# A change to a kernel

A Trainium2 kernel in raw Bass. Each change is traced through the code before it is run; then its result is given, and at the end why.

## The inputs

From the reference program:

~~~python
kernel_name = 'mk_audio_tower_d1_tok_audfeat512_r4_8bbcc0'
~~~

The reference program's inputs, by name, type and shape:

~~~text
x: float32 [8, 750, 128]
L0_tok_WQ: float32 [3, 128, 128]
L0_tok_WK: float32 [3, 128, 128]
L0_tok_WV: float32 [3, 128, 128]
L0_tok_BQ: float32 [128]
L0_tok_BK: float32 [128]
L0_tok_BV: float32 [128]
L0_attn_expand: float32 [128, 544]
L0_attn_project: float32 [256, 128]
L0_attn_position_bias_mult: float32 []
L0_ffn_router_w: float32 [64, 128]
L0_ffn_w1: float32 [512, 128]
L0_ffn_b1: float32 [512]
L0_ffn_w2: float32 [128, 512]
L0_ffn_b2: float32 [128]
~~~

## The kernel

This version passes the check below. Parts that the changes do not touch are left out, as marked.

~~~python
from contextlib import ExitStack
import concourse.bass as bass
from concourse import mybir
F32 = mybir.dt.float32
BF16 = mybir.dt.bfloat16
U32 = mybir.dt.uint32
ALU = mybir.AluOpType
ACT = mybir.ActivationFunctionType
AX = mybir.AxisListType
P = 128
B, LX = 8, 750
TAPS = 3
L = LX - TAPS + 1
NT = -(-L // P)
LP = NT * P
REST = L - (NT - 1) * P
HALF = L // 2
NH, DH = 8, 16
GH = 4
NG = NH // GH
KS = 6 * DH
# ... lines 22 to 28 stand in the diff
QUARTERS = 2 * NG
QT = NT // 2
QL = QT * P
QW = (QL, L - QL)
Q_PART = (0, 0, 0, 1, 1, 2)
K_PART = (0, 1, 2, 0, 1, 0)
def rows(t):
    return P if t < NT - 1 else REST
def plain_wait(eng, sem, value):
    eng.wait_ge(sem, value)
def token_attention(nc, ctx, hall, ahead, x, wq, wk, wv, bq, bk, bv):
    def sb(name, shape, dt):
        return ctx.enter_context(nc.sbuf_tensor(name, shape, dt))
    def psum(name, shape, dt):
        return ctx.enter_context(nc.psum_tensor(name, shape, dt))
    def sem(name):
        return ctx.enter_context(nc.semaphore(name))
    w_sb = {n: sb("w_" + n, [P, TAPS, P], F32) for n in "qkv"}
    b_col = {n: sb("b_" + n, [P, 1], F32) for n in "qk"}
    bv_row = sb("bv_row", [P, P], F32)
    ident = sb("ident", [P, P], F32)
    ident_bf = sb("ident_bf", [P, P], BF16)
    warm = sb("warm", [P, 1], F32)
    warm_in = sb("warm_in", [P, 512], BF16)
    xT = sb("xT", [P, 2, LX + 2], F32)
    qk_z = sb("qk_z", [P, 2, L], F32)
    qk_e = sb("qk_e", [P, 2, L], F32)
    parts = {n: sb("parts_" + n, [P, 3, LP], BF16) for n in "qk"}
    q_rep = sb("q_rep", [KM, 2, 2, NH, QL], BF16)
    k_rep = sb("k_rep", [KM, 2, NH, LP], BF16)
    v_z = sb("v_z", [P, NT * P], F32)
    v_e = sb("v_e", [P, NT * P], F32)
    v_hat = sb("v_hat", [P, 2, NT * NH, 32], F32)
    probs = sb("probs", [P, RING, QL], F32)
    out_T = sb("out_T", [P, NG, LP], F32)
    inv_sum = sb("inv_sum", [P, 2, 4 * GH], F32)
    neg_max = sb("neg_max", [P, 2, NH * NT], F32)
    neg_both = sb("neg_both", [P, GH * QT], F32)
    max_parts = sb("max_parts", [P, P], BF16)
    max_T = sb("max_T", [2 * GH * QT, P], BF16)
    ps_a = psum("ps_a", [P, 6, 512], F32)
    ps_pv = psum("ps_pv", [P, 512], F32)
    ps_misc = psum("ps_misc", [P, 512], F32)
    warm_set = sem("a_warm_set")
    loaded = {n: sem("a_loaded_" + n) for n in "qkv"}
    ident_steps = sem("a_ident_steps")
    ident_set = sem("a_ident_set")
    ones_set = sem("a_ones_set")
    v_padded = sem("a_v_padded")
    padded = sem("a_padded")
    x_loaded = [sem(f"a_x_loaded{u}") for u in range(2)]
    p_exp = sem("p_exp")
    p_neg = sem("p_neg")
    p_hi = sem("p_hi")
    p_res = sem("p_res")
    p_mid = sem("p_mid")
    p_split = sem("p_split")
    conv_full = sem("a_conv_full")
    z_copied = sem("a_z_copied")
    z_exped = sem("a_z_exped")
    z_negd = sem("a_z_negd")
    qk_elu = sem("a_qk_elu")
    part_1 = sem("a_part_1")
    qk_resid = sem("a_qk_resid")
    part_2 = sem("a_part_2")
    qk_split = sem("a_qk_split")
    v_ready = sem("a_v_ready")
    q_rep_done = [sem(f"a_q_rep_done{u}") for u in range(2)]
    k_rep_done = [sem(f"a_k_rep_done{g}") for g in range(NG)]
    sc_full = sem("b_sc_full")
    sc_max = sem("b_sc_max")
    mx_both = sem("b_mx_both")
    mx_hi = sem("b_mx_hi")
    mx_split = sem("b_mx_split")
    mx_turned = sem("b_mx_turned")
    mx_copied = sem("b_mx_copied")
    mx_rows = sem("b_mx_rows")
    st_full = sem("c_st_full")
    p_ready = sem("c_p_ready")
    pv_done = sem("c_pv_done")
    pv_copied = sem("c_pv_copied")
    o_turned = sem("c_o_turned")
    o_inv = sem("c_o_inv")
    o_done = sem("c_o_done")
    block = ctx.enter_context(nc.Block())
    PADDED = 6
    def passed(n, which):
        return 4 * n - 2 + ("q", "k", "v0", "v1").index(which) + 1
    def bank_of(n, i):
        if n == 0:
            return ps_a[:, i, :] if i < 5 else ps_pv
        return ps_a[:, 5, :] if (n, i) == (1, 1) else ps_misc
    REP = TERMS * 16
    def replicate_q(eng, n, u, t):
        eng.dma_start(q_rep[DH * t:DH * (t + 1), n % 2, u, :, :],
                      parts["q"][:, Q_PART[t], QL * u:QL * (u + 1)]).then_inc(q_rep_done[u], 16)
    def replicate_k(eng, n, g, t):
        eng.dma_start(k_rep[DH * t:DH * (t + 1), n % 2, GH * g:GH * (g + 1), :],
                      parts["k"][GH * DH * g:GH * DH * (g + 1), K_PART[t], :]).then_inc(k_rep_done[g], 16)
    def probs_step(it, s):
        cb, cs = (it, s - LAG) if s >= LAG else (it - 1, s + STEPS - LAG)
# ... lines 130 to 135 stand in the diff
    def _(sp):
        def load_x(n):
            sp.dma_start(xT[:, n % 2, 0:LX], x[n, :, :]).then_inc(x_loaded[n % 2], 16)
        def load_w(n, w):
            sp.dma_start(w_sb[n][:, :, :], w).then_inc(loaded[n], 16)
        load_w("q", wq)
        load_x(0)
        sp.dma_start(b_col["q"][:, :], bq.rearrange("(c o) -> c o", o=1)).then_inc(loaded["q"], 16)
        ahead["load_mult"](sp)
        load_w("k", wk)
        sp.dma_start(b_col["k"][:, :], bk.rearrange("(c o) -> c o", o=1)).then_inc(loaded["k"], 16)
        load_w("v", wv)
        sp.dma_start(bv_row[:, :], bass.AP(tensor=bv.tensor, offset=0, ap=[[0, P], [1, P]])).then_inc(loaded["v"], 16)
        load_x(1)
        sp.wait_ge(padded, PADDED)
        for t, j in sorted(enumerate(Q_PART), key=lambda tj: tj[1]):
            sp.wait_ge((p_hi, p_mid, p_split)[j], 2)
            replicate_q(sp, 0, 0, t)
        for t in range(TERMS):
            replicate_q(sp, 0, 1, t)
        sp.wait_ge(p_split, 4)
        for t in range(TERMS):
            replicate_k(sp, 0, 1, t)
        def replicate_all_q(n):
            sp.wait_ge(qk_split, 2 * (n - 1) + 1)
            for u in range(2):
                if n > 1:
                    sp.wait_ge(p_ready, (n - 2) * 96 + 72 + 24 * u)
                for t in range(TERMS):
                    replicate_q(sp, n, u, t)
        def replicate_all_k(n):
            sp.wait_ge(qk_split, 2 * (n - 1) + 2)
            for g in range(NG):
                for t in range(TERMS):
                    replicate_k(sp, n, g, t)
        def maxima_rows(mb, k):
            g, u = k // 2, k % 2
            sp.wait_ge(mx_copied, mb * QUARTERS + k + 1)
            sp.dma_start(q_rep[KS:KM, mb % 2, u, GH * g:GH * g + GH, :], max_T[:, :]).then_inc(mx_rows, 16)
        for it in range(B):
            n = it + 1
            if it > 0:
                maxima_rows(it - 1, 3)
            maxima_rows(it, 0)
            if n < B:
                replicate_all_q(n)
            maxima_rows(it, 1)
            if n + 1 < B:
                sp.wait_ge(conv_full, CONVS * it + CONVS)
                load_x(n + 1)
            if n < B:
                replicate_all_k(n)
            maxima_rows(it, 2)
            if it == B - 1:
                ahead["load"](sp)
        maxima_rows(B - 1, 3)
    @block.gpsimd
    def _(pool):
        pool.memset(ident[:, :], 0.0).then_inc(ident_steps, 1)
        pool.wait_ge(ident_steps, 1)
        pool.affine_select(out=ident[:, :], in_=ident[:, :], compare_op=ALU.not_equal, fill=1.0, base=0,
                           pattern=[[-1, P]], channel_multiplier=1).then_inc(ident_steps, 1)
        pool.wait_ge(ident_steps, 2)
        pool.tensor_copy(ident_bf[:, :], ident[:, :]).then_inc(ident_set, 1)
        pool.wait_ge(ident_set, 1)
        def first_third(i):
            w, cols = i // 2, slice(HALF * (i % 2), HALF * (i % 2) + HALF)
            pool.wait_ge(p_mid, i + 1)
            pool.tensor_tensor(parts["qk"[w]][:, 2, cols], qk_e[:, w, cols], parts["qk"[w]][:, 1, cols], ALU.subtract).then_inc(p_split, 1)
        ahead["distances"](pool)
        for i in range(4):
            first_third(i)
        pool.wait_ge(p_split, 4)
        pool.memset(k_rep[KS:KM, :, :, :], 1.0).then_inc(ones_set, 1)
        pool.wait_ge(ones_set, 1)
        ahead["start_scales"](pool)
        def negative(n, which):
            t = {"q": qk_e[:, 0, :], "k": qk_e[:, 1, :], "v0": v_e[:, 0:4 * P], "v1": v_e[:, 4 * P:NT * P]}[which]
            pool.wait_ge(z_exped, passed(n, which))
            pool.tensor_scalar(t, t, 1.0, -1.0, ALU.min, ALU.add).then_inc(z_negd, 1)
# ... lines 216 to 241 left out
    def _(act):
        act.wait_ge(ident_set, 1)
        act.activation(warm[:, :], ident[:, 0:1], ACT.Exp)
        def first_exp(i):
# ... lines 246 to 249 left out
            act.activation(qk_e[:, w, cols], bank_of(0, i)[:, 0:HALF], ACT.Exp, bias=b_col["qk"[w]][:, 0:1]).then_inc(p_exp, 1)
# ... lines 251 to 258 left out
        def exp_qk(n, w):
# ... lines 260 to 262 left out
                act.wait_ge(qk_split, 2 * (n - 2) + i + 1)
            else:
                act.wait_ge(p_split, 2 * i + 2)
            act.activation(qk_e[:, i, :], qk_z[:, i, :], ACT.Exp).then_inc(z_exped, 1)
        def exp_v(n, r):
            t = slice(4 * r * P, (4, NT)[r] * P)
            act.wait_ge(z_copied, CONVS * n + 5 + r)
            if n > 0:
                act.wait_ge(v_ready, 2 * (n - 1) + r + 1)
            act.activation(v_e[:, t], v_z[:, t], ACT.Exp).then_inc(z_exped, 1)
        def high_part(n, w):
            i = "qk".index(w)
            act.wait_ge(qk_elu, 2 * (n - 1) + i + 1)
            for done in (q_rep_done if w == "q" else k_rep_done):
                act.wait_ge(done, REP * n)
            act.copy(parts[w][:, 0, 0:L], qk_z[:, i, :]).then_inc(part_1, 1)
        def middle_part(n, w):
            i = "qk".index(w)
            act.wait_ge(qk_resid, 2 * (n - 1) + i + 1)
            act.copy(parts[w][:, 1, 0:L], qk_e[:, i, :]).then_inc(part_2, 1)
        def maxima_turned(mb, k):
            m = mb * QUARTERS + k
            act.wait_ge(mx_turned, m + 1)
            if m > 0:
                act.wait_ge(mx_rows, 16 * m)
            act.copy(max_T[:, :], ps_misc[0:2 * GH * QT, 0:P // 2].bitcast(BF16)).then_inc(mx_copied, 1)
        def copy_output(cb, i):
            act.wait_ge(pv_done, cb * STEPS + NT * i + NT)
            u = i % 2
            act.copy(out_T[:, i // 2, QL * u:QL * u + QW[u]], ps_pv[:, 0:QW[u]]).then_inc(pv_copied, 1)
        def between(it, s):
            n = it + 1
            if s == 0 and it > 0:
                maxima_turned(it - 1, 3)
            if s in (6, 12, 18) and it < B:
                maxima_turned(it, s // 6 - 1)
            for cb in (it - 1, it):
                i = (s + (it - cb) * STEPS - LAG - 2 - (NT - 1)) / NT
                if 0 <= cb < B and i in range(4):
                    copy_output(cb, int(i))
            if n < B:
                if s == 6:
                    middle_part(n, "q")
                if s == 11:
                    exp_v(n, 0)
                if s == 13:
                    exp_v(n, 1)
        def after(it, s):
            n = it + 1
            if n < B:
                if s == 0:
                    exp_qk(n, "q")
                if s == 4:
                    high_part(n, "q")
                if s == 6:
                    exp_qk(n, "k")
                if s == 10:
                    high_part(n, "k")
                if s == 11:
                    middle_part(n, "k")
        ahead["bias_exp"](act, 0)
        first_exp(0)
        first_high(0)
        for i in range(1, 4):
            first_exp(i)
            first_middle(i - 1)
            first_high(i)
        first_middle(3)
        act.wait_ge(padded, PADDED)
        for t, j in sorted(enumerate(K_PART), key=lambda tj: tj[1]):
            act.wait_ge((p_hi, p_mid, p_split)[j], 4)
            replicate_k(act, 0, 0, t)
        exp_v(0, 0)
        exp_v(0, 1)
        ahead["bias_exp"](act, 1)
        for it in range(B + 1):
            for s in range(STEPS):
                c = probs_step(it, s)
                for j in range(GH):
                    if c and (it < B or j % 2 == 0):
# ... lines 343 to 355 stand in the diff
                after(it, s)
    @block.vector
    def _(dve):
        dve.memset(warm_in[:, :], 0.0625).then_inc(warm_set, 1)
        for n in "qk":
            dve.memset(parts[n][:, :, L:LP], 0.0).then_inc(padded, 1)
        dve.memset(out_T[:, :, L:LP], 1.0).then_inc(padded, 1)
        dve.memset(neg_max[:, :, :], 0.0).then_inc(padded, 1)
        dve.memset(max_parts[:, :], 0.0).then_inc(padded, 1)
        dve.memset(v_hat[:, :, :, DH:32], 0.0).then_inc(padded, 1)
        dve.wait_ge(padded, PADDED)
        dve.memset(v_hat[:, :, :, DH:DH + 1], 1.0).then_inc(v_padded, 1)
        def first_elu(i):
            w, cols = i // 2, slice(HALF * (i % 2), HALF * (i % 2) + HALF)
            dve.wait_ge(p_exp, i + 1)
            dve.tensor_scalar(qk_e[:, w, cols], qk_e[:, w, cols], 1.0, -1.0, ALU.min, ALU.add).then_inc(p_neg, 1)
            dve.wait_ge(p_neg, i + 1)
            dve.scalar_tensor_tensor(qk_z[:, w, cols], bank_of(0, i)[:, 0:HALF], b_col["qk"[w]][:, 0:1], qk_e[:, w, cols],
                                     ALU.add, ALU.max).then_inc(z_copied, 1)
        def first_residue(i):
            w, cols = i // 2, slice(HALF * (i % 2), HALF * (i % 2) + HALF)
            dve.wait_ge(p_hi, i + 1)
            dve.tensor_tensor(qk_e[:, w, cols], qk_z[:, w, cols], parts["qk"[w]][:, 0, cols], ALU.subtract).then_inc(p_res, 1)
        def copy_qk(n, i):
            w, cols = i // 2, slice(HALF * (i % 2), HALF * (i % 2) + HALF)
            dve.wait_ge(conv_full, CONVS * n + i + 1)
            if i % 2 == 0 and n > 1:
                dve.wait_ge(qk_resid, 2 * (n - 2) + w + 1)
            dve.tensor_scalar(qk_z[:, w, cols], bank_of(n, i)[:, 0:HALF], b_col["qk"[w]][:, 0:1], None, ALU.add).then_inc(z_copied, 1)
        def copy_v(n, r):
            t, nt = slice(4 * r * P, (4, NT)[r] * P), (4, 2)[r]
            if n == 0 and r == 0:
                dve.wait_ge(loaded["v"], 32)
            dve.wait_ge(conv_full, CONVS * n + 5 + r)
            dve.tensor_tensor(v_z[:, t].rearrange("p (n d) -> p n d", d=P),
                              bank_of(n, 4 + r)[:, 0:nt * P].rearrange("p (n d) -> p n d", d=P),
                              bv_row[:, :].unsqueeze(1).broadcast_to([P, nt, P]), ALU.add).then_inc(z_copied, 1)
        def elu_qk(n, w):
            i = "qk".index(w)
            dve.wait_ge(z_negd, passed(n, w))
            dve.tensor_tensor(qk_z[:, i, :], qk_z[:, i, :], qk_e[:, i, :], ALU.max).then_inc(qk_elu, 1)
        def elu_v(n, r):
            t, nt = slice(4 * r * P, (4, NT)[r] * P), (4, 2)[r]
            dve.wait_ge(z_negd, passed(n, f"v{r}"))
            if n > 1:
                dve.wait_ge(pv_done, (n - 1) * STEPS)
            dve.tensor_tensor(v_hat[:, n % 2, 4 * r * NH:(4 * r + nt) * NH, 0:DH],
                              v_z[:, t].rearrange("p (n d) -> p n d", d=DH),
                              v_e[:, t].rearrange("p (n d) -> p n d", d=DH), ALU.max).then_inc(v_ready, 1)
        def outputs(cb, g, r):
            nt, k = (4, 2)[r], cb * 4 + 2 * g + r + 1
            dve.wait_ge(o_turned, k)
            o = ps_misc[:, 0:nt * P].rearrange("p (n d) -> p n d", d=32)
            dve.reciprocal(inv_sum[:, r, 0:nt * GH], o[:, :, DH]).then_inc(o_inv, 1)
            dve.wait_ge(o_inv, k)
            h = hall[:, cb * LP + 4 * r * P:cb * LP + (4 * r + nt) * P].rearrange("p (t c) -> p t c", c=P)
            dve.tensor_tensor(h[:, :, GH * DH * g:GH * DH * (g + 1)].rearrange("p t (n d) -> p t n d", d=DH),
                              o[:, :, 0:DH].rearrange("p (t n) d -> p t n d", t=nt),
                              inv_sum[:, r, 0:nt * GH].rearrange("p (t n) -> p t n", t=nt).unsqueeze(3).broadcast_to([P, nt, GH, DH]),
                              ALU.mult).then_inc(o_done, 1)
        def maxima(mb, k):
            m, w = mb * QUARTERS + k, GH * QT
            dve.wait_ge(sc_max, mb * 72 + 18 * k + 18)
            if m > 0:
                dve.wait_ge(mx_turned, m)
            dve.tensor_tensor(neg_both[:, :], neg_max[:, 0, w * k:w * k + w], neg_max[:, 1, w * k:w * k + w], ALU.min).then_inc(mx_both, 1)
            dve.wait_ge(mx_both, m + 1)
            dve.tensor_copy(max_parts[:, 0:w], neg_both[:, :]).then_inc(mx_hi, 1)
            dve.wait_ge(mx_hi, m + 1)
            dve.tensor_tensor(max_parts[:, w:2 * w], neg_both[:, :], max_parts[:, 0:w], ALU.subtract).then_inc(mx_split, 1)
        def row_max(it, s, c):
            g, t, j = s // 12, s % 12 // 2, s % 2 * 2
            col = ((2 * g + t // QT) * GH + j) * QT + t % QT
            dve.wait_ge(sc_full, it * 72 + 3 * s + c + 1)
            if c < 2:
                col += c * QT
                dve.tensor_reduce(neg_max[0:rows(t), 0, col:col + 1], ps_a[0:rows(t), c, :], AX.X, ALU.max, negate=True).then_inc(sc_max, 1)
            else:
                dve.tensor_reduce(neg_max[0:rows(t), 1, col:col + QT + 1:QT],
                                  ps_a[0:rows(t), 2, 0:2 * (L - 512)].rearrange("p (a l) -> p a l", a=2),
# ... lines 436 to 464 left out
                if s in (18, 23):
                    elu_v(n, (s - 18) // 5)
            if 0 < it < B and s in (19, 20, 21, 22):
                if s == 19:
                    dve.wait_ge(o_done, it * 4)
                ahead["statistics"](dve, it - 1, plain_wait, s - 19)
        first_elu(0)
        first_residue(0)
        for i in range(1, 4):
            first_elu(i)
            first_residue(i)
        copy_v(0, 0)
        copy_v(0, 1)
        copy_qk(1, 0)
        ahead["bias_sigmoid"](dve)
        elu_v(0, 0)
        elu_v(0, 1)
        for it in range(B + 1):
            for s in range(STEPS):
                before(it, s)
                if it < B:
                    row_max(it, s, 0)
                between(it, s)
                if it < B:
                    row_max(it, s, 1)
                    row_max(it, s, 2)
    @block.tensor
    def _(pe):
        held = []
        def take(reader, value):
            if held:
                pe.wait_ge(*held.pop())
            held.append((reader, value))
            return ps_misc
        def scores_T(it, cb, cs, j):
            g, qh, kt = cs // 12, cs % 12 // NT, cs % NT
            n, h = GH * cs + j, GH * g + j
            out = ps_a[:, 3 + n % 3, :]
            if it == B:
                out = pair_slot(n)[:, j % 2, :]
                if j % 2 == 0 and n < GH * (STEPS - LAG) + 4:
                    pe.wait_ge(sc_max, it * 72)
                if j % 2 == 0 and n > GH * (STEPS - LAG):
                    pe.wait_ge(p_ready, cb * 96 + n - 4)
            elif cb > 0 or n >= 3:
                pe.wait_ge(p_ready, cb * 96 + n - 2)
            else:
                pe.wait_ge(z_copied, (4, 5, CONVS + 2)[n])
            if cb == 0 and n == 0:
                pe.wait_ge(ones_set, 1)
                pe.wait_ge(v_padded, 1)
            if kt == 0 and j == 0:
                pe.wait_ge(mx_rows, 16 * (cb * QUARTERS + cs // NT + 1))
            pe.matmul(out[0:rows(kt), 0:QW[qh]], k_rep[0:KM, cb % 2, h, kt * P:kt * P + rows(kt)],
                      q_rep[0:KM, cb % 2, qh, h, 0:QW[qh]], start=True, stop=True).then_inc(st_full, 1)
        def scores(it, s, c):
            g, t, j = s // 12, s % 12 // 2, s % 2 * 2
            if s > 0 or it > 0:
                pe.wait_ge(sc_max, it * 72 + 3 * s + c - 2)
            else:
                pe.wait_ge(z_copied, c + 1)
            if s % 12 == 0 and c == 0:
                pe.wait_ge(k_rep_done[g], REP * (it + 1))
            if s in (0, 2 * QT) and c == 0:
                pe.wait_ge(q_rep_done[t // QT], REP * (it + 1))
            for i in range(2) if c == 2 else (c,):
                h = GH * g + j + i
                out = ps_a[0:rows(t), 2, (L - 512) * i:(L - 512) * (i + 1)] if c == 2 else ps_a[0:rows(t), c, :]
                last = pe.matmul(out, q_rep[0:KS, it % 2, t // QT, h, t % QT * P:t % QT * P + rows(t)],
                                 k_rep[0:KS, it % 2, h, 512:L] if c == 2 else k_rep[0:KS, it % 2, h, 0:512], start=True, stop=True)
            last.then_inc(sc_full, 1)
        def apply(cb, cs):
            g, kt, w = cs // 12, cs % NT, QW[cs // NT % 2]
            pe.wait_ge(p_ready, cb * 96 + GH * cs + GH)
            if cs == 0:
                pe.wait_ge(v_ready, cb * 2 + 2)
            if kt == 0 and (cb > 0 or cs > 0):
                pe.wait_ge(pv_copied, cb * 4 + cs // NT)
            elif kt == 0:
                pe.wait_ge(z_copied, CONVS)
# ... lines 545 to 551 stand in the diff
                take(z_copied, CONVS * n + i + 1)
            if tap == 0 and i == 0:
                pe.wait_ge(x_loaded[n % 2], 16 * (n // 2) + 16)
            if tap == 0 and n == 0 and i % 2 == 0:
                pe.wait_ge(loaded["qk"[i // 2]], 32)
            lo = tap + HALF * (i % 2)
            ins = pe.matmul(bank_of(n, i)[:, 0:HALF], w_sb["qk"[i // 2]][:, tap, :], xT[:, n % 2, lo:lo + HALF],
                            start=(tap == 0), stop=(tap == TAPS - 1))
            if tap == TAPS - 1:
                ins.then_inc(conv_full, 1)
        def conv_v(n, t):
            r = t // 4
            if t == 0 and n == 0:
                pe.wait_ge(loaded["v"], 32)
            if t % 4 == 0 and n > 0:
                take(z_copied, CONVS * n + 5 + r)
            for tap in range(TAPS):
                last = pe.matmul(bank_of(n, 4 + r)[0:rows(t), (t % 4) * P:(t % 4 + 1) * P],
                                 xT[:, n % 2, tap + t * P:tap + t * P + rows(t)],
                                 w_sb["v"][:, tap, :], start=(tap == 0), stop=(tap == TAPS - 1))
            if t in (3, NT - 1):
                last.then_inc(conv_full, 1)
        def turn_outputs(cb, g, r):
            nt = (4, 2)[r]
            bank = take(o_done, cb * 4 + 2 * g + r + 1)
            pe.wait_ge(pv_copied, cb * 4 + 2 * g + 2)
            for t in range(nt):
                last = pe.transpose(bank[:, t * P:(t + 1) * P], out_T[:, g, (4 * r + t) * P:(4 * r + t + 1) * P], ident[:, :])
            last.then_inc(o_turned, 1)
        def turn_maxima(mb, k):
            m = mb * QUARTERS + k
            bank = take(mx_copied, m + 1)
            pe.wait_ge(mx_split, m + 1)
            pe.transpose(bank[:, 0:P // 2].bitcast(BF16), max_parts[:, :], ident_bf[:, :]).then_inc(mx_turned, 1)
        def chunk(it, s):
            n = it + 1
            if n < B:
                if s < 6:
                    conv_tap(n, 2 + s // 3, s % 3)
                elif s < 12:
                    conv_v(n, s - 6)
            if n + 1 < B and s >= STEPS - AHEAD:
                conv_tap(n + 1, (s - 18) // 3, s % 3)
            if it > 0 and s in turns(it):
                k = turns(it).index(s)
                turn_outputs(it - 1, k // 2, k % 2)
        pe.wait_ge(warm_set, 1)
        for _ in range(9):
            pe.matmul(ps_pv[:, :], warm_in[:, 0:P], warm_in[:, :], start=True, stop=True)
        for i in range(4):
            for tap in range(TAPS):
                conv_tap(0, i, tap)
        for t in range(NT):
            conv_v(0, t)
        for i in range(2):
            for tap in range(TAPS):
                conv_tap(1, i, tap)
        pe.wait_ge(ident_set, 1)
        pe.wait_ge(padded, PADDED)
        for it in range(B + 1):
            for s in range(STEPS):
                c = probs_step(it, s)
                if it < B:
                    scores(it, s, 0)
                if c:
                    scores_T(it, *c, 0)
# ... lines 618 to 624 stand in the diff
                    turn_maxima(it - 1, 3)
                if s in (6, 12, 18) and it < B:
                    turn_maxima(it, s // 6 - 1)
                if it < B:
                    scores(it, s, 1)
                    scores(it, s, 2)
                if c:
                    scores_T(it, *c, 2)
                    scores_T(it, *c, 3)
                chunk(it, s)
QK = 16
E2 = 256
NE, CAP = 64, 128
FFN = 512
NF = FFN // P
EPS = 1e-5
NEG = -1e30
def gated_ahead(nc, ctx, hall, expand, project, pos_mult, router_T, w1_T, b1, w2_T, b2):
    def sb(name, shape, dt):
        return ctx.enter_context(nc.sbuf_tensor(name, shape, dt))
    def sem(name):
        return ctx.enter_context(nc.semaphore(name))
    expand_sb = sb("expand_sb", [P, 2 * QK + 2 * E2], F32)
    qk_w = sb("qk_w", [P, 2, 6, QK], F32)
    project_sb = sb("project_sb", [P, 2, P], F32)
    router_sb = sb("router_sb", [P, NE], F32)
    w1_sb = sb("w1_sb", [P, FFN], F32)
    w2_sb = sb("w2_sb", [P, NF, P], F32)
    b1_col = sb("b1_col", [P, NF], F32)
    b2_row = sb("b2_row", [P, P], F32)
    mult_col = sb("mult_col", [P, 1], F32)
    ident = sb("ident2", [P, P], F32)
    ident_bf = sb("ident2_bf", [P, P], BF16)
    mask_q = sb("mask_q", [P, P], BF16)
    mask_k = sb("mask_k", [P, P], BF16)
    before_bf = sb("before_bf", [P, P], BF16)
    ones_bf = sb("ones_bf", [P, P], BF16)
    expert_i = sb("expert_i", [P, NE], mybir.dt.int32)
    expert = sb("expert", [P, NE], F32)
    dist_i = sb("dist_i", [P, L], mybir.dt.int32)
    bias_fac = sb("bias_fac", [P, L], F32)
    take_out = sb("take_out", [KS, 2, 2], F32)
    half_neg = sb("half_neg", [P, NT], F32)
    mv2 = sb("mv2", [P, NT, 2], F32)
    st2 = sb("st2", [P, NT, 6], F32)
    rs = {n: sb("rs_" + n, [P, NT], F32) for n in ("v", "v2", "v3", "z", "zr", "znmr")}
    rs_all = sb("rs_all", [P, B * 3 * NT], F32)
    nx1 = sb("nx1", [P, NT, P], F32)
    nx2 = sb("nx2", [P, NT, P], F32)
    hn = sb("hn", [P, 2, NT, P], F32)
    loaded = sem("g_loaded")
    made = sem("g_made")
    by_term = sem("g_by_term")
    biased = sem("g_biased")
    mult_loaded = sem("g_mult_loaded")
    dist_made = sem("g_dist_made")
    N_MADE = 21
    N_DIST = 5
    S = {n: sem("g_" + n) for n in ("x_stat", "x_agg", "x_pool", "x_nx1", "x_nx2", "x_hn", "x_turned")}
    def scale(n, which, t=None):
        return rs_all[:, bass.ds((n * 3 + which) * NT + (t or 0), NT if t is None else 1)]
    def load(sp):
        for dst, src in ((expand_sb[:, :], expand), (project_sb[:, :, :], project.rearrange("(a p) n -> p a n", a=2)),
                         (router_sb[:, :], router_T), (w1_sb[:, :], w1_T), (w2_sb[:, :, :], w2_T.rearrange("(f p) n -> p f n", f=NF)),
                         (b1_col[:, :], b1), (b2_row[:, :], bass.AP(tensor=b2.tensor, offset=0, ap=[[0, P], [1, P]]))):
            sp.dma_start(dst, src).then_inc(loaded, 16)
    def load_mult(sp):
        sp.dma_start(mult_col[:, :], bass.AP(tensor=pos_mult.tensor, offset=0, ap=[[0, P], [1, 1]])).then_inc(mult_loaded, 16)
    def distances(pool):
        count = [0]
        def step(ins):
            count[0] += 1
            ins.then_inc(dist_made, 1)
            pool.wait_ge(dist_made, count[0])
        step(pool.iota(dist_i[:, :], pattern=[[-1, L]], base=0, channel_multiplier=1))
        step(pool.tensor_copy(bias_fac[:, :], dist_i[:, :]))
        pool.wait_ge(mult_loaded, 16)
        step(pool.tensor_scalar(mult_col[:, :], mult_col[:, :], -1.0, None, ALU.mult))
        step(pool.tensor_scalar(bias_fac[:, :], bias_fac[:, :], -1.0, mult_col[:, 0:1], ALU.mult, ALU.add))
        step(pool.tensor_scalar(bias_fac[:, :], bias_fac[:, :], 80.0, None, ALU.min))
# ... lines 705 to 725 left out
        for n, which, edges in ((0, 0, ((3, -1.0),)), (0, 1, ((5, -1.0),)),
                                (1, 0, ((1, -1.0), (3, 0.0), (4, -1.0), (5, 0.0))), (1, 1, ((2, -1.0), (3, 0.0)))):
# ... lines 728 to 732 left out
    def bias_exp(act, k):
# ... lines 734 to 737 left out
        act.activation(bias_fac[:, :], bias_fac[:, :], ACT.Exp).then_inc(biased, 1)
# ... lines 739 to 837 left out
def gated_units(nc, ctx, G, hall, out):
# ... lines 839 to 895 left out
    S = {n: sem("g_" + n) for n in (
        "x_nx2T", "x_qk", "x_part_a", "x_left", "x_part_b", "x_rep", "x_val", "x_gel", "x_vals", "x_loc", "x_gel_l", "x_localT",
        "y_sc", "y_max", "y_hi", "y_split", "y_turned_max", "y_maxT", "y_rows", "y_st", "y_raw", "y_p", "y_att",
        "y_inv", "y_norm", "y_turned", "y_attT", "y_proj", "y_h2",
        "z_stat", "z_agg", "z_var", "z_r", "z_nmr", "z_nx3_act", "z_nx3_dve", "z_turned", "z_nx3T", "z_logit", "z_lg", "z_top", "z_topi",
        "z_topf", "z_is", "z_d", "z_e", "z_sum", "z_p1", "z_p2", "z_w", "z_chosen", "z_weights", "z_ranked", "z_rank",
# ... lines 902 to 994 left out
    def _(act):
# ... lines 996 to 1031 left out
        def exponential(n, k):
            w = L - P * k
            act.wait_ge(S["y_st"], n * NT + k + 1)
            act.activation(p_raw[0:rows(k), p_off[k]:p_off[k] + w], flat("scores_T", n, k)[0:rows(k), 0:w], ACT.Exp,
                           scale=QK ** -0.5).then_inc(S["y_raw"], 1)
        def router_exp(n):
# ... lines 1038 to 1040 left out
            act.activation(lg_e[:, :, :], lg_d[:, :, :], ACT.Exp).then_inc(S["z_e"], 1)
# ... lines 1042 to 1051 left out
        for it in range(-1, B + 1):
# ... lines 1053 to 1072 left out
            if y or z:
                act.activation(table[:, 1:2], table[:, 0:1], ACT.Exp)
# ... lines 1075 to 1090 left out
    def _(dve):
# ... lines 1092 to 1127 left out
        def row_max(n, t):
            dve.wait_ge(S["y_sc"], n * NT + t + 1)
            dve.tensor_reduce(nmax[0:rows(t), t:t + 1], flat("scores", n, t)[0:rows(t), 0:min(P * (t + 1), L)],
# ... lines 1131 to 1183 left out
        def weigh(n, k):
            w = L - P * k
            dve.wait_ge(S["y_raw"], n * NT + k + 1)
            dve.tensor_tensor(p_T[0:rows(k), p_off[k]:p_off[k] + w], p_raw[0:rows(k), p_off[k]:p_off[k] + w],
                              bias_fac[0:rows(k), 0:w], ALU.mult).then_inc(S["y_p"], 1)
# ... lines 1189 to 1262 left out
    def _(pe):
# ... lines 1264 to 1309 left out
        def scores(n, t):
# ... lines 1311 to 1314 left out
            for a, b in pieces(0, w):
                diag = b == w
                last = pe.matmul(o[0:rows(t), a:b], qk_rep[0:KS, 0, t * P:t * P + rows(t)], qk_rep[0:KS, 1, a:b],
                                 start=True, stop=not diag)
                if diag:
                    last = pe.matmul(o[0:rows(t), t * P:w], ident_bf[0:rows(t), 0:rows(t)], mask_q[0:rows(t), 0:rows(t)],
# ... lines 1321 to 1326 left out
        def scores_T(n, k):
# ... lines 1328 to 1331 left out
            for a, b in pieces(0, w):
                diag = a == 0
                last = pe.matmul(o[0:rows(k), a:b], qk_rep[0:KM, 1, k * P:k * P + rows(k)], qk_rep[0:KM, 0, k * P + a:k * P + b],
                                 start=True, stop=not diag)
                if diag:
                    last = pe.matmul(o[0:rows(k), 0:rows(k)], ident_bf[0:rows(k), 0:rows(k)], mask_k[0:rows(k), 0:rows(k)],
                                     start=False, stop=True)
            last.then_inc(S["y_st"], 1)
        def attend(n):
            o = take("attend", n, 0, "y_norm", n + 1)
            pe.wait_ge(S["x_vals"], n * 2 + 2)
            for t in range(NT):
                pe.wait_ge(S["y_p"], n * NT + t + 1)
                c = 512 * (t // 3) + (P + 1) * (t % 3)
                for k in range(t + 1):
                    q = p_off[k] + P * (t - k)
                    last = pe.matmul(o[:, c:c + P + 1], p_T[0:rows(k), q:q + P], vals[0:rows(k), k, :],
# ... lines 1349 to 1380 left out
        def ranks(n):
            o = take("ranks", n, 0, "z_rank", n * 3 + 2)
            pe.wait_ge(S["z_chosen"], n + 1)
            for t in range(NT):
                for u in range(t + 1):
                    last = pe.matmul(o[:, t * NE:(t + 1) * NE], (before_bf if u == t else ones_bf)[0:rows(u), :],
                                     chosen[0:rows(u), u, :], start=(u == 0), stop=(u == t))
            for u in range(NT):
                last = pe.matmul(o[:, NT * NE:(NT + 1) * NE], ones_bf[0:rows(u), :], chosen[0:rows(u), u, :],
# ... lines 1390 to 1461 left out
def kernel(**inputs):
# ... lines 1463 to 1467 left out
    order = {"Q": [h * DH + d for d in range(DH) for h in range(NH)],
             "K": [(g * GH + j) * DH + d for g in range(NG) for d in range(DH) for j in range(GH)],
# ... lines 1470 to 1489 left out
~~~

## The check

Each version is built for the chip and then run in the instruction-level simulator with its race detector on. The run must end, and the outputs must be finite and agree with the reference within bounds. A version can fail by a data race, a semaphore race, a deadlock, NaN or inf, wrong values, a read of memory that it has not written, or a refusal by the build. The simulator fills memory that was never written with NaN and refuses most reads of bytes that still belong to an earlier tile.

## Change 1, to the kernel above

~~~diff
--- before.py
+++ after.py
@@ -22,7 +22,7 @@
 KM = KS + 2
 STEPS = NG * 2 * NT
 LAG = 9
-RING = 16
+RING = 20
 CONVS = 6
 AHEAD = 6
 TERMS = 6
@@ -130,6 +130,8 @@
         return (cb, cs) if 0 <= cb < B else None
     def turns(it):
         return (13, 14, 16, 17) if it < B else (1, 2, LAG + 2, LAG + 3)
+    def slot(cb, n):
+        return (cb * GH * STEPS + n) % RING
     def pair_slot(n):
         return ps_a[:, n // 2 % 3 * 2:n // 2 % 3 * 2 + 2, :]
     @block.sync
@@ -343,13 +345,13 @@
                         cb, cs = c
                         n, kt, w = GH * cs + j, cs % NT, QW[cs // NT % 2]
                         act.wait_ge(st_full, cb * 96 + n + (2 if it == B else 1))
-                        if j == 0 and (cb > 0 or cs >= 4):
-                            act.wait_ge(pv_done, cb * STEPS + cs - 3)
+                        if j == 0 and (cb > 0 or cs >= 5):
+                            act.wait_ge(pv_done, cb * STEPS + cs - 4)
                         if it == B:
-                            act.activation(probs[0:rows(kt), n % RING:n % RING + 2, 0:w], pair_slot(n)[0:rows(kt), :, 0:w],
+                            act.activation(probs[0:rows(kt), slot(cb, n):slot(cb, n) + 2, 0:w], pair_slot(n)[0:rows(kt), :, 0:w],
                                            ACT.Exp, scale=DH ** -0.5).then_inc(p_ready, 2)
                         else:
-                            act.activation(probs[0:rows(kt), n % RING, 0:w], ps_a[0:rows(kt), 3 + n % 3, 0:w], ACT.Exp,
+                            act.activation(probs[0:rows(kt), slot(cb, n), 0:w], ps_a[0:rows(kt), 3 + n % 3, 0:w], ACT.Exp,
                                            scale=DH ** -0.5).then_inc(p_ready, 1)
                     if j == 1:
                         between(it, s)
@@ -545,7 +547,7 @@
             for j in range(GH):
                 n = GH * cs + j
                 last = pe.matmul(ps_pv[32 * j:32 * j + 32, 0:w], v_hat[0:rows(kt), cb % 2, kt * NH + GH * g + j, :],
-                                 probs[0:rows(kt), n % RING, 0:w], start=(kt == 0), stop=(kt == NT - 1), tile_position=(0, 32 * j))
+                                 probs[0:rows(kt), slot(cb, n), 0:w], start=(kt == 0), stop=(kt == NT - 1), tile_position=(0, 32 * j))
             last.then_inc(pv_done, 1)
         def conv_tap(n, i, tap):
             if tap == 0 and n > 0 and (n, i) != (1, 1):
@@ -618,7 +620,8 @@
                     scores_T(it, *c, 1)
                 p = s - LAG - 2
                 cb, cs = (it, p) if p >= 0 else (it - 1, p + STEPS)
-                if 0 <= cb < B and cs % 2 == 1:
+                if 0 <= cb < B and cs % 3 == 2:
+                    apply(cb, cs - 2)
                     apply(cb, cs - 1)
                     apply(cb, cs)
                 if s == 0 and it > 0:
~~~

### Trace

1. The hunks, in order.
   - `RING` goes 16 → 20: `probs` becomes `[P, 20, 384]` F32.
   - `slot(cb, n)` is new: a ring index over all batches.
   - ACT: the `pv_done` wait changes from `cs - 3` to `cs - 4` with guard `cs >= 5`, and both `probs` writes use `slot`.
   - PE `apply`: the `probs` read uses `slot`.
   - PE main loop: applies go out in threes at `cs % 3 == 2` instead of pairs. This touches the timing of `ps_pv`, `pv_done`, `pv_copied` and `v_ready`.

2. Space. `probs` grows by 4·384·4 = 6144 bytes per partition, from 24576 to 30720.
   - Token part: w_sb 4608, b_col 8, bv_row 512, ident 512, ident_bf 256, warm 4, warm_in 1024, xT 6016, qk_z 5984, qk_e 5984, parts 9216, q_rep 24576, k_rep 24576, v_z 3072, v_e 3072, v_hat 12288, probs 30720, out_T 6144, and the five small ones 1072. Sum: 139644.
   - `gated_ahead`: about 30380, with `dist_i` and `bias_fac` 2992 each, `nx1`, `nx2` and `hn` 12288 together, and weights and small tensors for the rest.
   - `hall` is declared in lines left out. Its indexing reaches B·LP = 6144 columns, so it takes 24576 bytes if F32.
   - The total is near 194600. The Trainium skill's SBUF page gives about 208 KiB usable, which is 212992. Some 18 KB stay free, alignment aside. The printed allocations fit.

3. Ring index. GH·STEPS = 96 and 96 % 20 = 16, so a plain `n % 20` would jump between batches. `slot` counts on instead: cb=0, n=95 gives 15; cb=1, n=0 gives 96 % 20 = 16; cb=1, n=4 gives 0. The sequence is unbroken. Writer and reader both use `slot(cb, n)` with the same pair, so each apply names the bytes written for it.

4. Could the paired write at `it == B` run past slot 19? There cb = 7, 672 % 20 = 12, and j is 0 or 2, so n is even. The slot is therefore even and at most 18, and `18:20` is in bounds. For n = 60 the slot is 732 % 20 = 12, and the pair covers 12 and 13, which are `slot(7, 60)` and `slot(7, 61)`. The APs stay three-dimensional with equal shapes.

5. Overwrite protection. Step G in global count (24·cb + cs) writes 4 slots, last used by step G−5. ACT waits `pv_done >= cb * STEPS + cs - 4`, meaning applies 0..G−5 are complete.
   - First trips: cs 0..4 of batch 0 use slots 0..19 for the first time. cs=5 writes slots 0..3 and waits for 1, so apply 0 is done.
   - Middle: cb=1, cs=0 writes slots 16..19, last used by global step 19 (76..79 → 16..19). The wait is 24−4 = 20, so applies 0..19 are done.
   - Last: cb=7, cs=23 waits 168+19 = 187, covering global step 186 = 191−5.
   
   The wait sits at j == 0 and covers the step's four heads. `pv_done` is on the last matmul of each apply, and the TensorE page states that matmuls complete in program order. No write meets an unfinished read.

6. Does the tripling leave any apply unissued or reordered? cs values 2, 5, …, 23 cover 0..23 exactly, in order. At `it == B`, cs = s + 13. The triggers are s = 1 (12..14), 4, 7 and 10 (21..23), and the batch-7 groups with p = 2, 5, 8, 11 fall inside it = 7 at s = 13, 16, 19, 22. All 192 increments occur.

7. Does a deadlock arise, ACT waiting for an apply that PE has not reached? Group {3m, 3m+1, 3m+2} is issued at PE step s = 3m+13, whose `scores_T` step is 3m+4. By the overwrite wait of step 5, ACT first needs apply 3m at G = 3m+5, one step later. Before that group PE needs `scores_T(…, 0)` and `(…, 1)` of step 3m+4, which wait on `p_ready` of heads n−3 and n−2 at most. Those lie in step 3m+3 or earlier heads of 3m+4. In detail, `cb * 96 + n - 2` with n = 4(3m+4)+1 is met when head n−3 has finished, in step 3m+3. ACT at 3m+3 needs only apply 3m−2, of an older group. The group itself waits for `p_ready` through step 3m+2. No cycle closes here.

8. The final pass uses pairs: `scores_T` waits `cb * 96 + n - 4`. At cs=16 (s=1), n=64 needs 60 heads, so steps up to 14. ACT at 15 and 16 needs applies 10 and 11, issued at it=7, s=22. ACT at 17 needs apply 12, issued at s=1 after the scores of heads 64 and 65 of cs=16. ACT at 16 j=2 needs `st_full` of heads 66 and 67, which PE issues after the group; the group waits on `p_ready` through step 14 and, at apply 12, on `pv_copied` >= 30, which ACT's copy at it=7, s=22 gives. This advances.

9. `copy_output(cb, i)` waits `pv_done >= cb*STEPS + 6i + 6` inside ACT's `between` at s = 16+6i. Apply 6i+5 is the end of a triple (5, 11, 17, 23) and is issued at PE s = 6i+16, after heads j=0 and 1 only. ACT reaches `between` after j=1, so it needs no later head. Apply 6i then waits `pv_copied >= 4cb + i`: its triple goes out at `scores_T` step 6i+4, whereas that copy runs at ACT step 6i+1. Both waits are satisfiable, and `ps_pv` is still not overwritten before evacuation.

10. Other readers of the moved applies.
    - `elu_v(n)` waits `(n - 1) * STEPS` for the reuse of `v_hat[n % 2]`. The last apply of batch n−2 is issued at it = n−1, s = 10, and the DVE step is 18 or 23. The data is still protected by the count.
    - The first apply of a batch moves to s = 13 and waits `v_ready >= cb*2+2`, whose writer runs in the preceding `it` (or before the loop for batch 0).
    - `cs == 0` of batch 0 still waits `z_copied >= CONVS`, so the convolution's use of `ps_pv` is finished.
    - `out_T`: `copy_output(cb, 0)` waits on an apply issued at s = 16. The transposes reading its g=0 half are issued at s = 13 and 14, earlier on the in-order matmul queue. For g=1 they are at 16 and 17, while copy i=2 waits on an apply at s = 28. Order is kept.

11. Interaction with `take`. Triples fall at s ≡ 1 mod 3, while `turn_maxima` sits at s = 0, 6, 12, 18. The `mx_copied` wait that PE later pops is met by ACT's `between` of that same s. ACT there needs only applies issued at s−1 or before, by step 7. This closes too.

12. Accumulation and semaphores: `start=(kt == 0)` and `stop=(kt == NT - 1)` still fall on the same applies, and triples {0,1,2}, {3,4,5} stay inside a group of six. `pv_done` has increments only in `apply`, and the printed `p_ready` increments are only in ACT, +1 or +2 per head count. Waits keep one meaning.

13. Weighing. No fault was found. The riskiest access is ACT's write of `probs[…, slot(cb, n), …]` across a batch boundary. It is closed by `act.wait_ge(pv_done, cb * STEPS + cs - 4)` together with the continuous `slot`. What remains open is space held by allocations in lines left out, with about 18 KB of margin. The forecast is that the version passes.

Verdict before the run: it passes the check (chance of passing: 91 in 100).

### Result

The version passed the check. It also gave the right result on a Trainium2 chip.

## Why change 1 passed

A near version failed with a data race:

~~~text
RaceCondition: Single-core race (core 0)
WRITE(probs) without proper synchronization with prior op READ(probs) which is PE instruction #422, but this WRITE is only synchronized with PE instructions through #420.
Prior Instruction I-5285 :  PE Matmult wait:S[c_p_ready]>=88 out=[dt.float32@ps_pv_set:[[512, 32], [1, 364]]] in=[dt.float32@probs_set+1536:[[7680, 128], [1, 364]], dt.float32@v_hat_set+896:[[3072, 128], [1, 32]]] start_tensor_calc=False stop_tensor_calc=False tile_size=(128, 32) tile_position=(0, 0) 
[cut]
~~~

From that version to this one:

~~~diff
--- before.py
+++ after.py
@@ -131,4 +131,6 @@
     def turns(it):
         return (13, 14, 16, 17) if it < B else (1, 2, LAG + 2, LAG + 3)
+    def slot(cb, n):
+        return (cb * GH * STEPS + n) % RING
     def pair_slot(n):
         return ps_a[:, n // 2 % 3 * 2:n // 2 % 3 * 2 + 2, :]
@@ -347,8 +349,8 @@
                             act.wait_ge(pv_done, cb * STEPS + cs - 4)
                         if it == B:
-                            act.activation(probs[0:rows(kt), n % RING:n % RING + 2, 0:w], pair_slot(n)[0:rows(kt), :, 0:w],
+                            act.activation(probs[0:rows(kt), slot(cb, n):slot(cb, n) + 2, 0:w], pair_slot(n)[0:rows(kt), :, 0:w],
                                            ACT.Exp, scale=DH ** -0.5).then_inc(p_ready, 2)
                         else:
-                            act.activation(probs[0:rows(kt), n % RING, 0:w], ps_a[0:rows(kt), 3 + n % 3, 0:w], ACT.Exp,
+                            act.activation(probs[0:rows(kt), slot(cb, n), 0:w], ps_a[0:rows(kt), 3 + n % 3, 0:w], ACT.Exp,
                                            scale=DH ** -0.5).then_inc(p_ready, 1)
                     if j == 1:
@@ -546,5 +548,5 @@
                 n = GH * cs + j
                 last = pe.matmul(ps_pv[32 * j:32 * j + 32, 0:w], v_hat[0:rows(kt), cb % 2, kt * NH + GH * g + j, :],
-                                 probs[0:rows(kt), n % RING, 0:w], start=(kt == 0), stop=(kt == NT - 1), tile_position=(0, 32 * j))
+                                 probs[0:rows(kt), slot(cb, n), 0:w], start=(kt == 0), stop=(kt == NT - 1), tile_position=(0, 32 * j))
             last.then_inc(pv_done, 1)
         def conv_tap(n, i, tap):
~~~

The easiest place to break is the batch boundary. The code gives `GH * STEPS` = 96 heads per batch, and 96 % 20 = 16, so a slot taken from `n` alone jumps back at each new batch. The wait `pv_done, cb * STEPS + cs - 4` covers applies up to five steps back, which is right only if slots repeat every five steps across batches.

The near version had that wait but used `n % RING`. Its message names a read at `probs_set+1536` with `c_p_ready` >= 88. Counted in elements, 1536 / 384 is slot 4, and 88 is batch 0, `cs` = 21, where n = 84 and 84 % 20 = 4. The racing write is likely batch 1, n = 4 (`cs` = 1). It waits for `pv_done` >= 21, that is applies 0 to 20, while apply 21 reads the slot. PE issues the triple 21 to 23 only after `scores_T` heads 0 and 1 of that step, so `st_full` does not cover it either.

With `slot(cb, n)`, that head gets (96 + 4) % 20 = 0, last read by apply 20, which the same wait covers. Writers and reader use the same function. The earlier ring of 16 needed no batch term, since 96 % 16 = 0. The rule comes from the code and the message.

The trace in hindsight. The forecast was right. Steps 3 and 5 decided it: the unbroken slot sequence, and the wait of `cs - 4` covering global step G−5, with batch 1, `cs` = 0 recounted as slots 16 to 19 against a wait of 20. Step 2 rested in part on left-out lines: the type of `hall`. The pass settles that the space suffices, and that the tripled applies in steps 7 to 11 do not deadlock in this program. The chip run gave the right result too.

To carry over. When a ring's length changes in a kernel that indexes it by a per-batch counter, check whether the batch length is a multiple of the ring; if not, the index must run on across batches for a wait that goes back a whole ring, counted in steps, to protect the right slot.
